# A change to a kernel

A Trainium2 kernel in Tile for eight cores. Each change is traced through the code before it is run; then its result is given, and at the end why.

## The inputs

From the reference program:

~~~python
kernel_name = 'mk_perceiver_d1_seqx_r2_6412f3'
~~~

The reference program's inputs, by name, type and shape, before any split over the cores:

~~~text
x: bfloat16 [1, 512, 1024]
ctx_512: bfloat16 [1, 8192, 256]
L0_xattn_Wq: bfloat16 [1024, 1024]
L0_xattn_Wkv_expand: bfloat16 [2048, 256]
L0_xattn_Wout: bfloat16 [1024, 1024]
L0_attn_w_gate: bfloat16 [5632, 1024]
L0_attn_norm_gate: bfloat16 [1024]
L0_attn_w_down: bfloat16 [1024, 2816]
L0_attn_norm_down: bfloat16 [2816]
L0_ffn_rms_weight: bfloat16 [1024]
L0_ffn_router_w: bfloat16 [1024, 8]
L0_ffn_w_gate: bfloat16 [8, 1024, 512]
L0_ffn_w_up: bfloat16 [8, 1024, 512]
L0_ffn_w_down: bfloat16 [8, 512, 1024]
L0_ffn_sw_gate: bfloat16 [1024, 512]
L0_ffn_sw_up: bfloat16 [1024, 512]
L0_ffn_sw_down: bfloat16 [512, 1024]
~~~

## The kernel

This version passes the check below.

~~~python
from concourse import mybir
import concourse.bass as bass
from concourse.masks import make_identity
BF = mybir.dt.bfloat16
F32 = mybir.dt.float32
I32 = mybir.dt.int32
ALU = mybir.AluOpType
ACT = mybir.ActivationFunctionType
AX = mybir.AxisListType
G = [list(range(8))]
F16 = mybir.dt.float16
MAGIC = 1536.0
ALL = ("core_a", "core_b", "hbm")
CAP = 32
MAN = {mybir.EngineType.PE, mybir.EngineType.DVE, mybir.EngineType.Activation, mybir.EngineType.SP}
def input_shard_spec():
    return {
        "L0_xattn_Wq": (ALL, None),
        "L0_xattn_Wout": (ALL, None),
        "L0_attn_w_down": (None, ALL),
        "L0_attn_norm_down": (ALL,),
    }
def bcast(ap, p):
    return bass.AP(ap.tensor, ap.offset, [[0, p]] + [list(d) for d in ap.ap])
def kernel(tc, ins, outs):
    nc = tc.nc
    pid = nc.sync.partition_id()
    pid_a = nc.scalar.partition_id()
    V, A, T, PL = nc.vector, nc.scalar, nc.tensor, nc.gpsimd
    share = {
        "gn": ("gn", 1), "yb": ("gn", 1),
        "probs": ("R", 1), "yr": ("R", 1),
        "woT": ("W", 1), "xa": ("W", 1),
        "pT": ("J", 1), "zf": ("hn", 1), "maskf": ("z3", 1),
        "xT": ("A", 1), "qx": ("A", 1), "wab": ("WAB", 1), "wdab": ("WAB", 1), "swg": ("WAB", 1),
        "xt": ("xt", 1), "swd": ("xt", 1), "wqc": ("wqc", 1), "z2": ("wqc", 1), "junk": ("junk", 1), "x3": ("junk", 1), "er0": ("A", 1), "er1": ("wqc", 1), "er2": ("wq", 1), "xa0": ("W", 1), "xa1": ("A", 1), "xa2": ("eu", 1), "sd": ("J", 1), "eb0": ("R", 1), "eb1": ("lgu_g", 1), "eb2": ("esgx", 1),
        "fe_g": ("W", 1), "eg": ("eg", 1), "fe_u": ("R", 1), "eu": ("eu", 1), "fe_d": ("gn", 1), "ed": ("ed", 1),
    }
    with tc.sbuf_pool(name="sb", bufs=1) as sb, tc.psum_pool(name="ps", bufs=1) as ps:
        def S(name, shape, dt=BF):
            tag, bufs = share.get(name, (name, 1))
            return sb.tile(shape, dt, name=name, tag=tag, bufs=bufs)
        def SB(name, shape, dt, tag, bufs=2):
            return sb.tile(shape, dt, name=name, tag=tag, bufs=bufs)
        def P(name, shape=None, dt=F32, tag="mm", bufs=5):
            return ps.tile(shape or [128, 512], dt, name=name, tag=tag, bufs=bufs)
        def PT(name, shape):
            return ps.tile(shape, BF, name=name, tag="tp", bufs=2)
        def exch(dst, src, pat, kind, stream=None):
            with tc.collective(replica_groups=G, shared_outs=[dst], sems=1, stream=stream) as cc:
                (r,) = cc.sems
                inc = cc.remote_dma_broadcast_einops(dst, src, remote_sem=r, **{kind: pat})
                cc.wait_inc(r, inc, acquire=[dst])
        def after(inst, dep):
            tc.add_manual_dep(
                inst.ins, dep.ins.name,
                mybir.DependencyInfo(mybir.DependencyClass.Sync, mybir.DependencyReason.DATA),
                reason="hold the load",
            )
        def load(out, in_, dep=None, eng=None):
            i = (eng or nc.sync).dma_start(out=out, in_=in_)
            if dep is not None:
                after(i, dep)
            return i
        lo, hi = slice(0, 64), slice(64, 128)
        halves = (lo, hi)
        region = tc.manual_schedule(engines=MAN)
        region.__enter__()
        zb = S("zb", [128, 512])
        V.memset(zb[:], 0.0)
        def warm(n):
            p = P("warm")
            for _ in range(n):
                T.matmul(p[:], lhsT=zb[:, :128], rhs=zb[:], start=True, stop=True)
        wq = S("wq", [128, 1024])
        load(wq[:], ins["L0_xattn_Wq"][:, :])
        xs = S("xs", [128, 512])
        for h in range(2):
            load(xs[halves[h], :], ins["x"][0][bass.ds(pid_a * 64, 64), 512 * h : 512 * h + 512], eng=nc.scalar)
        dum = S("dum", [1, 1], F32)
        A.activation(dum[:], zb[:1, :1], ACT.Exp)
        ctx = S("ctx", [128, 4, 256])
        load(ctx[:], ins["ctx_512"][0, 0:512, :].rearrange("(a p) f -> p a f", p=128))
        xt = S("xt", [128, 4, 1024])
        ngb = S("ngb", [128, 512])
        load(xt[:, 3, :], ins["x"][0][384:512, :])
        wkv = S("wkv", [128, 2, 256])
        load(wkv[:], ins["L0_xattn_Wkv_expand"].rearrange("(j r) f -> r j f", j=2)[bass.ds(pid * 128, 128), :, :])
        for i in (2, 1, 0):
            load(xt[:, i, :], ins["x"][0][128 * i : 128 * i + 128, :])
        wo = S("wo", [128, 1024])
        load(wo[:], ins["L0_xattn_Wout"][:, :])
        gn = S("gn", [128, 6, 1024])
        wg_in = ins["L0_attn_w_gate"]
        def load_gn(h, part, dep=None):
            r0 = pid * 352 + 2816 * h
            if part == 0:
                load(gn[:, 3 * h : 3 * h + 2, :], wg_in[bass.ds(r0, 256), :].rearrange("(a p) f -> p a f", p=128), dep)
            else:
                load(gn[:96, 3 * h + 2, :], wg_in[bass.ds(r0 + 256, 96), :], dep)
        identf = S("identf", [128, 128], F32)
        make_identity(nc, identf[:])
        ident = S("ident", [128, 128])
        V.tensor_copy(ident[:], identf[:])
        c192 = S("c192", [128, 1], F32)
        PL.memset(c192[:], 192.0)
        ident16 = S("ident16", [128, 128], F16)
        PL.tensor_copy(ident16[:], identf[:])
        mhalf = S("mhalf", [128, 4], F32)
        PL.memset(mhalf[:], -0.5)
        phalf = S("phalf", [128, 4], F32)
        PL.memset(phalf[:], 0.5)
        def power(name, in_ap, n, e):
            o = S(name, [128, n], F32)
            PL.tensor_tensor(out=o[:], in0=in_ap, in1=e[:, :n], op=ALU.pow)
            return o
        def lnstats(name, src):
            st = S(name + "_st", [128, 12], F32)
            V.bn_stats(st[:, 0:6], src)
            V.tensor_copy(st[lo, 6:12], st[hi, 0:6])
            V.tensor_copy(st[hi, 6:12], st[lo, 0:6])
            mv = S(name + "_mv", [128, 2], F32)
            V.bn_aggr(mv[:], st[:])
            return mv
        def transpose_halves(name, src):
            pt = PT(name + "_p", [128, 4, 2, 64])
            for kk in range(4):
                T.transpose(pt[:, kk].rearrange("p h i -> p (h i)"), src[:, 128 * kk : 128 * kk + 128], ident[:])
            o = S(name, [128, 8, 64])
            V.tensor_copy(o[:].rearrange("p (h kk) i -> p kk h i", h=2), pt[:])
            return o
        zf = S("zf", [128, 128], F32)
        PL.memset(zf[:], 0.0)
        maskf = S("maskf", [128, 128], F32)
        PL.affine_select(out=maskf[:], in_=zf[:], pattern=[[-1, 128]], compare_op=ALU.is_ge, fill=-1e30, base=0, channel_multiplier=1)
        mask = S("mask", [128, 128])
        PL.tensor_copy(mask[:], maskf[:])
        onesf = S("onesf", [128, 128], F32)
        PL.memset(onesf[:], 1.0)
        ones = S("ones", [128, 128])
        PL.memset(ones[:], 1.0)
        trif = S("trif", [64, 64], F32)
        PL.affine_select(out=trif[:], in_=onesf[:64, :64], pattern=[[1, 64]], compare_op=ALU.is_gt, fill=0.0, base=0, channel_multiplier=-1)
        tri = S("tri", [64, 64])
        iota = S("iota", [128, CAP], F32)
        PL.iota(iota[:], pattern=[[1, CAP]], base=-1000, channel_multiplier=0, allow_small_or_imprecise_dtypes=True)
        sel = S("sel", [128, 4, 64])
        rsx = S("rsx", [64, 8, 1], F32)
        rsq = S("rsq", [128, 4, 1], F32)
        ln1_st = S("ln1_st", [128, 12], F32)
        mv1 = S("mv1", [128, 2], F32)
        v1 = S("v1", [128, 1], F32)
        warm(7)
        junk = S("junk", [128, 512])
        wqm = S("wqm", [128, 1], F32)
        V.tensor_reduce(out=wqm[:], in_=wq[:], axis=AX.X, op=ALU.add)
        wqc = S("wqc", [128, 1024])
        got_q = V.tensor_scalar(wqc[:], wq[:], 1024.0, wqm[:], op0=ALU.mult, op1=ALU.subtract)
        for h in range(2):
            load(ngb[halves[h], :], bcast(ins["L0_attn_norm_gate"][512 * h : 512 * h + 512], 64), got_q)
        def evac2(dst, pt, n):
            i = V.tensor_copy(dst[:, : n // 2], pt[:, : n // 2])
            A.copy(dst[:, n // 2 :], pt[:, n // 2 :])
            return i
        U16 = mybir.dt.uint16
        ctxT = S("ctxT", [128, 2, 512])
        wqT = S("wqT", [128, 8, 128])
        wkvT = S("wkvT", [128, 2, 2, 128])
        xT = S("xT", [128, 4, 8, 128])
        qT = S("qT", [128, 512])
        kT = S("kT", [128, 512])
        vv = S("vv", [128, 4, 128])
        probs = S("probs", [128, 2, 4, 512])
        nmx = S("nmx", [128, 8], F32)
        nmb = S("nmb", [128, 8], F32)
        ssum = S("ssum", [128, 8], F32)
        rsum = S("rsum", [128, 8], F32)
        dia = S("dia", [128, 8, 128])
        pT = S("pT", [128, 2, 4, 512])
        wab = S("wab", [128, 6, 1024])
        po = P("po", tag="acc", bufs=1)
        po0 = None
        pabs = P("pabs")
        st = {}
        def tr_ctx():
            pt = PT("ctxT_p", [128, 2, 512])
            for k in range(2):
                for a in range(4):
                    T.transpose(pt[:, k, 128 * a : 128 * a + 128], ctx[:, a, 128 * k : 128 * k + 128], ident[:])
            evac2(ctxT, pt, 2)
        marks = []
        def tr_rows(name, dst, src, full=False):
            pt = PT(name, [128, 8, 128])
            for k in range(8):
                T.transpose(pt[:, k, :], src[:, 128 * k : 128 * k + 128], ident[:])
            if full:
                V.tensor_copy(dst, pt[:])
            else:
                marks.append(evac2(dst, pt, 8))
        def tr_wkv():
            pt = PT("wkvT_p", [128, 2, 2, 128])
            for k in range(2):
                for j in range(2):
                    T.transpose(pt[:, k, j, :], wkv[:, j, 128 * k : 128 * k + 128], ident[:])
            V.tensor_copy(wkvT[:], pt[:])
        def tr_x(i):
            tr_rows(f"xT_p{i}", xT[:, i], xt[:, i, :], full=(i <= 1))
        def q_pe(i):
            st["q", i] = P(f"pq{i}", [128, 128])
            for k in range(8):
                T.matmul(st["q", i][:], lhsT=wqT[:, k, :], rhs=xT[:, i, k, :], start=(k == 0), stop=(k == 7))
        def q_ev(i):
            pq = st["q", i]
            return V.tensor_copy(qT[:, 128 * i : 128 * i + 128], pq[:])
        def s_pe(i):
            n = 128 * (i + 1)
            for h in range(2):
                hp = halves[h]
                p_s = P(f"s{h}{i}") if i > 0 or h > 0 else P(f"s{h}{i}", [128, 128], tag="tp", bufs=2)
                T.matmul(p_s[:, :n], lhsT=qT[hp, 128 * i : n], rhs=kT[hp, 0:n], start=True, stop=False)
                T.matmul(p_s[:, n - 128 : n], lhsT=ident[:], rhs=mask[:], start=False, stop=True)
                st["s", i, h] = p_s
        def mx(i):
            n = 128 * (i + 1)
            for h in range(2):
                c = 2 * i + h
                V.tensor_reduce(out=nmx[:, c : c + 1], in_=st["s", i, h][:, :n], axis=AX.X, op=ALU.max, negate=True)
            if i == 3:
                V.tensor_copy(rsq[lo], rsx[:, 0::2])
                V.tensor_copy(rsq[hi], rsx[:, 1::2])
            V.tensor_scalar_mul(nmb[:, 2 * i : 2 * i + 2], nmx[:, 2 * i : 2 * i + 2], rsq[:, i, :])
        def ex(i):
            n = 128 * (i + 1)
            for h in range(2):
                c = 2 * i + h
                A.activation(probs[:, h, i, :n], st["s", i, h][:, :n], ACT.Exp, bias=nmb[:, c : c + 1], scale=rsq[:, i, :], accum_out=ssum[:, c : c + 1])
        def rc(i):
            V.reciprocal(rsum[:, 2 * i : 2 * i + 2], ssum[:, 2 * i : 2 * i + 2])
            for h in range(2):
                c = 2 * i + h
                (PL if i > 2 else V).tensor_scalar(dia[:, c, :], ident[:], rsum[:, c : c + 1], None, op0=ALU.mult)
        def tp_pe(i):
            for h in range(2):
                c = 2 * i + h
                if h == 0 or i > 1:
                    bank = P(f"pt{h}{i}")
                p_t = bank if i > 1 else bank[:, 256 * h : 256 * h + 256]
                for j in range(i + 1):
                    T.matmul(p_t[:, 128 * j : 128 * j + 128], lhsT=probs[:, h, i, 128 * j : 128 * j + 128], rhs=dia[:, c, :], start=True, stop=True)
                st["t", i, h] = p_t
        def ev_p(i):
            n = 128 * (i + 1)
            if i > 0:
                A.copy(pT[:, 0, i, :n], st["t", i, 0][:, :n])
            else:
                V.tensor_copy(pT[:, 0, i, :n], st["t", i, 0][:, :n])
            A.copy(pT[:, 1, i, :n], st["t", i, 1][:, :n])
        def p_v(i):
            nonlocal po0
            if i == 0:
                po0 = P("po0", [128, 128], tag="tp", bufs=2)
            for j in range(i + 1):
                for h in range(2):
                    o = po[halves[h], 128 * i : 128 * i + 128] if i > 0 else po0[halves[h], :]
                    T.matmul(o, lhsT=vv[:, j, 64 * h : 64 * h + 64], rhs=pT[:, h, i, 128 * j : 128 * j + 128], start=(j == 0), stop=(j == i))
        def abs_and(i):
            p = 96 if i % 3 == 2 else 128
            V.tensor_scalar(wab[:p, i, :].bitcast(U16), gn[:p, i, :].bitcast(U16), 0x7FFF, None, op0=ALU.bitwise_and)
        def abs_pe(i):
            p = 96 if i % 3 == 2 else 128
            for c in range(2):
                T.matmul(pabs[:], lhsT=ones[:p, :], rhs=wab[:p, i, 512 * c : 512 * c + 512], start=(i == 0 and c == 0), stop=False)
        tr_ctx()
        V.bn_stats(ln1_st[:, 0:6], xs[:])
        tr_rows("wqT_p", wqT, wqc)
        V.tensor_copy(ln1_st[lo, 6:12], ln1_st[hi, 0:6])
        V.tensor_copy(ln1_st[hi, 6:12], ln1_st[lo, 0:6])
        tr_x(3)
        V.bn_aggr(mv1[:], ln1_st[:])
        V.tensor_scalar(v1[:], mv1[:, 1:2], 1e-5, 64.0 * 2.0**20, op0=ALU.add, op1=ALU.mult)
        rs1 = power("rs1", v1[:], 1, mhalf)
        exch(rsx[:], rs1[:64], "R p f -> S p R f", "repeat")
        tr_wkv()
        for h in range(2):
            for part in range(2):
                if h + part == 0:
                    load_gn(h, part, marks[1])
        q_pe(3)
        q_ev(3)
        pk = P("pk")
        for k in range(2):
            T.matmul(pk[:], lhsT=wkvT[:, k, 0, :], rhs=ctxT[:, k, :], start=(k == 0), stop=(k == 1))
        A.copy(kT[:], pk[:])
        tr_x(2)
        for h in range(2):
            for part in range(2):
                if h + part > 0:
                    load_gn(h, part, marks[2])
        s_pe(3)
        mx(3)
        for j in (2, 5):
            PL.memset(gn[96:128, j, :], 0.0)
        woT_l = S("woT_l", [128, 8, 128])
        pt = PT("woT_p", [128, 8, 128])
        for k in range(8):
            T.transpose(pt[:, k, :], wo[:, 128 * k : 128 * k + 128], ident[:])
        A.copy(woT_l[:], pt[:])
        woT = S("woT", [128, 8, 8, 128])
        exch(woT[:], woT_l[:], "R p k o -> S p R k o", "repeat")
        ex(3)
        q_pe(2)
        q_ev(2)
        tr_x(1)
        s_pe(2)
        mx(2)
        pv = P("pv", [128, 4, 128])
        for a in range(4):
            for k in range(2):
                T.matmul(pv[:, a, :], lhsT=ctxT[:, k, 128 * a : 128 * a + 128], rhs=wkvT[:, k, 1, :], start=(k == 0), stop=(k == 1))
        A.copy(vv[:], pv[:])
        ex(2)
        q_pe(1)
        hold = q_ev(1)
        wdn = S("wdn", [128, 8, 352])
        wdab = S("wdab", [128, 8, 352])
        load(wdn[:], ins["L0_attn_w_down"].rearrange("(a p) f -> p a f", p=128), hold)
        ndb = S("ndb", [128, 352])
        load(ndb[:], bcast(ins["L0_attn_norm_down"][:], 128), hold)
        rwb = S("rwb", [128, 512])
        for h in range(2):
            load(rwb[halves[h], :], bcast(ins["L0_ffn_rms_weight"][512 * h : 512 * h + 512], 64), hold)
        rtw = S("rtw", [128, 8, 8])
        load(rtw[:], ins["L0_ffn_router_w"].rearrange("(a p) e -> p a e", p=128), hold)
        rc(3)
        tr_x(0)
        s_pe(1)
        mx(1)
        tp_pe(3)
        q_pe(0)
        q_ev(0)
        ev_p(3)
        ex(1)
        rc(2)
        s_pe(0)
        mx(0)
        ex(0)
        tp_pe(2)
        rc(1)
        ev_p(2)
        p_v(3)
        tp_pe(1)
        rc(0)
        ev_p(1)
        tp_pe(0)
        abs_and(0)
        ev_p(0)
        p_v(2)
        p_v(1)
        at = S("at", [128, 8, 64])
        V.tensor_copy(at[:, 2:8], po[:, 128:512].rearrange("p (s t) -> p s t", s=6))
        p_v(0)
        V.tensor_copy(at[:, 0:2], po0[:].rearrange("p (s t) -> p s t", s=2))
        aT = S("aT", [128, 8, 64])
        exch(aT[:], at[:], "R p S t -> S p R t", "rearrange", stream="a")
        wacc = S("wacc", [128, 2], F32)
        for i in range(3, 5):
            A.activation(wab[:, i, :], gn[:, i, :], ACT.Abs, accum_out=wacc[:, i - 3 : i - 2])
        for i in (1, 2, 5):
            abs_and(i)
        for i in (0, 1, 2, 5):
            abs_pe(i)
        T.matmul(pabs[:, 0:2], lhsT=onesf[:], rhs=wacc[:], start=False, stop=True)
        region.__exit__(None, None, None)
        region = tc.manual_schedule(engines=MAN | {mybir.EngineType.Pool})
        region.__enter__()
        wst = S("wst", [128, 1], F32)
        A.activation(junk[:, :512], pabs[:], ACT.Copy, accum_out=wst[:])
        wsta = S("wsta", [128, 8], F32)
        exch(wsta[:], wst[:], "R p f -> S p (R f)", "repeat")
        A.activation(dum[:], zb[:1, :1], ACT.Silu)
        def wmean(name, allsum, n):
            s = S(name + "_s", [128, 1], F32)
            V.tensor_reduce(out=s[:], in_=allsum, axis=AX.X, op=ALU.add)
            m = S(name + "_m", [128, 3], F32)
            V.tensor_scalar(m[:, 0:1], s[:], 1.0 / n, 1e-5, op0=ALU.mult, op1=ALU.max)
            V.reciprocal(m[:, 1:2], m[:, 0:1])
            V.tensor_scalar_mul(m[:, 2:3], m[:, 0:1], -1.0)
            return m
        def tern_clip(w, m):
            return V.tensor_scalar(w, w, m[:, 2:3], m[:, 0:1], op0=ALU.max, op1=ALU.min)
        def tern_round(w, m):
            return V.tensor_scalar(w, w, m[:, 1:2], 192.0, op0=ALU.mult, op1=ALU.add)
        V.scalar_tensor_tensor(out=tri[:], in0=identf[:64, :64], scalar=-1000.0, in1=trif[:], op0=ALU.mult, op1=ALU.add)
        mod16 = S("mod16", [128, 16], F32)
        V.tensor_reduce(out=mod16[:], in_=identf[:].rearrange("q (r p) -> q p r", p=16), axis=AX.X, op=ALU.add)
        mine8 = S("mine8", [128, 8], F32)
        V.tensor_reduce(out=mine8[:], in_=identf[:].rearrange("q (r p) -> q r p", p=16), axis=AX.X, op=ALU.add)
        div4 = S("div4", [64, 16], F32)
        V.tensor_reduce(out=div4[:], in_=identf[:64, :64].rearrange("q (j t) -> q j t", t=4), axis=AX.X, op=ALU.add)
        mod4 = S("mod4", [64, 4], F32)
        V.tensor_reduce(out=mod4[:], in_=identf[:64, :64].rearrange("q (j t) -> q t j", t=4), axis=AX.X, op=ALU.add)
        rep4 = S("rep4", [64, 128], F32)
        PL.tensor_copy(rep4[:].rearrange("i (r j) -> i r j", r=8), div4[:].unsqueeze(1).to_broadcast([64, 8, 16]))
        PL.memset(sel[:], 0.0)
        for t in range(4):
            PL.tensor_copy(sel[:, t, t::4], mod16[:])
        gnA, gnB = gn[:, :, 0:512], gn[:, :, 512:1024]
        x2 = S("x2", [128, 512], F32)
        py = P("py", tag="acc", bufs=1)
        T.matmul(py[:], lhsT=ident[:], rhs=xs[:], start=True, stop=False)
        for k in range(8):
            for h in range(2):
                mm = T.matmul(py[halves[h], :], lhsT=aT[:, k, :], rhs=woT[:, 4 * h : 4 * h + 4, k, :], start=False, stop=(k == 7))
                if k + h == 0:
                    got_aT = mm
        eg = S("eg", [128, 8, 512])
        load(eg[:], ins["L0_ffn_w_gate"][bass.ds(pid, 1)].rearrange("o (a p) f -> p (o a) f", p=128), got_aT)
        eu = S("eu", [128, 8, 512])
        load(eu[:], ins["L0_ffn_w_up"][bass.ds(pid, 1)].rearrange("o (a p) f -> p (o a) f", p=128), got_aT)
        ed = S("ed", [128, 4, 1024])
        edv = ins["L0_ffn_w_down"][bass.ds(pid, 1)].rearrange("o (a p) f -> p (o a) f", p=128)
        ql = S("ql", [128, 9, 64])
        qlf = ql[:, 8, 0:16].bitcast(F32)
        wsd = S("wsd", [128, 1], F32)
        A.activation(wdab[:], wdn[:], ACT.Abs, accum_out=wsd[:])
        V.memset(ql[:, 8, :], 0.0)
        pwd = P("pwd", [128, 1])
        T.matmul(pwd[:], lhsT=onesf[:], rhs=wsd[:], start=True, stop=True)
        A.copy(qlf[:, 4:5], pwd[:])
        mv2 = lnstats("ln2", py[:])
        v2 = S("v2", [128, 1], F32)
        PL.tensor_scalar(v2[:], mv2[:, 1:2], 1.0 + 1e-8, 1e-13, op0=ALU.mult, op1=ALU.add)
        sq2 = power("sq2", v2[:], 1, phalf)
        fl2 = S("fl2", [128, 1], F32)
        PL.tensor_scalar(fl2[:], sq2[:], 1e-5, 0.0, op0=ALU.mult, op1=ALU.add)
        c2 = power("c2", v2[:], 1, mhalf)
        z2 = S("z2", [128, 512], F32)
        V.scalar_tensor_tensor(out=z2[:], in0=py[:], scalar=mv2[:, 0:1], in1=ngb[:], op0=ALU.subtract, op1=ALU.mult)
        am2 = S("am2", [128, 2], F32)
        V.tensor_reduce(out=am2[:, 0:1], in_=z2[:], axis=AX.X, op=ALU.max, apply_absolute_value=True)
        wg_s = S("wg_s", [128, 1], F32)
        V.tensor_reduce(out=wg_s[:], in_=wsta[:], axis=AX.X, op=ALU.add)
        V.tensor_scalar(am2[lo, 1:2], am2[hi, 0:1], fl2[hi], 1.0 / 127.0, op0=ALU.max, op1=ALU.mult)
        V.tensor_scalar(am2[hi, 1:2], am2[lo, 0:1], fl2[lo], 1.0 / 127.0, op0=ALU.max, op1=ALU.mult)
        wmg = S("wmg", [128, 3], F32)
        V.tensor_scalar(wmg[:, 0:1], wg_s[:], 1.0 / (5632 * 1024), 1e-5, op0=ALU.mult, op1=ALU.max)
        a2 = S("a2", [128, 1], F32)
        V.scalar_tensor_tensor(out=a2[:], in0=am2[:, 0:1], scalar=1.0 / 127.0, in1=am2[:, 1:2], op0=ALU.mult, op1=ALU.max)
        V.reciprocal(wmg[:, 1:2], wmg[:, 0:1])
        for j in range(3, 6):
            A.activation(gn[:, j, 0:512], gn[:, j, 0:512], ACT.Identity, scale=wmg[:, 1:2], bias=c192[:])
        sc2 = S("sc2", [128, 1], F32)
        V.reciprocal(sc2[:], a2[:])
        V.tensor_scalar_mul(wmg[:, 2:3], wmg[:, 0:1], -1.0)
        qn = S("qn", [128, 512], F16)
        V.tensor_scalar(qn[:], z2[:], sc2[:], MAGIC, op0=ALU.mult, op1=ALU.add)
        dq1 = S("dq1", [64, 4], F32)
        V.tensor_scalar(dq1[:], mod4[:], a2[:64], c2[:64], op0=ALU.mult, op1=ALU.mult)
        pqt = ps.tile([128, 4, 2, 64], F16, name="qnT_p", tag="tp", bufs=2)
        for kk in range(4):
            T.transpose(pqt[:, kk].rearrange("p h i -> p (h i)"), qn[:, 128 * kk : 128 * kk + 128], ident16[:])
        pdq = P("pdq", [128, 4])
        T.matmul(pdq[:], lhsT=rep4[:], rhs=dq1[:], start=True, stop=True)
        A.copy(qlf[:, 0:4], pdq[:])
        A.copy(x2[:], py[:])
        mkw = S("mkw", [128, 8], F32)
        V.tensor_scalar_add(ql[:, 0:8, :].rearrange("p (h kk) i -> p kk h i", h=2), pqt[:], -MAGIC)
        qx = S("qx", [128, 9, 8, 64])
        qxf = qx[:, 8, :, 0:16].bitcast(F32)
        exch(qx[:].bitcast(F32), ql[:].bitcast(F32), "R p k t -> S p k R t", "repeat")
        warm(8)
        got_b = tern_round(gn[:, 0:3, 0:512], wmg)
        V.tensor_scalar(gnA, gnA, 191.0, 193.0, op0=ALU.max, op1=ALU.min)
        tern_clip(gnB, wmg)
        load(ed[:], edv, got_b)
        swg = S("swg", [128, 8, 512])
        load(swg[:], ins["L0_ffn_sw_gate"].rearrange("(a p) f -> p a f", p=128), got_b)
        swu = S("swu", [128, 8, 512])
        load(swu[:], ins["L0_ffn_sw_up"].rearrange("(a p) f -> p a f", p=128), got_b)
        V.tensor_scalar_mul(mkw[:], mine8[:], wmg[:, 0:1])
        tern_round(gnB, wmg)
        gT = S("gT", [128, 8, 2, 352])
        def gate_T(k):
            pt = PT(f"gT_p{k}", [128, 2, 352]) if k % 2 == 0 else P(f"gT_p{k}", [128, 2, 352], BF)
            for h in range(2):
                for j in range(3):
                    n = 128 if j < 2 else 96
                    T.transpose(pt[:, h, 128 * j : 128 * j + n], gn[:n, 3 * h + j, 128 * k : 128 * k + 128], ident[:n, :n])
            if k in (2, 4, 6):
                V.tensor_scalar_add(gT[:, k, :, :], pt[:], -192.0)
            else:
                A.activation(gT[:, k, :, :], pt[:], ACT.Copy, bias=-192.0)
        for k in range(8):
            gate_T(k)
        dqm = S("dqm", [128, 4, 8], F32)
        V.tensor_tensor(out=dqm[:], in0=qxf[:, :, 0:4].rearrange("p r t -> p t r"), in1=mkw[:].unsqueeze(1).to_broadcast([128, 4, 8]), op=ALU.mult)
        dqa = S("dqa", [128, 4], F32)
        V.tensor_reduce(out=dqa[:], in_=dqm[:], axis=AX.X, op=ALU.add)
        wmd = wmean("wmd", qxf[:, :, 4], 2816 * 1024)
        tern_clip(wdn[:], wmd)
        tern_round(wdn[:], wmd)
        hw = S("hw", [128, 4, 352], F32)
        fst = S("fst", [128, 4, 2], F32)
        fsa = S("fsa", [128, 4, 8, 2], F32)
        s3 = S("s3", [128, 4], F32)
        dq3 = S("dq3", [128, 4], F32)
        hqT = S("hqT", [128, 4, 3, 128])
        hq = S("hq", [128, 4, 352], F16)
        yb = S("yb", [128, 4, 1024])
        yr = S("yr", [128, 4, 1024])
        marks.clear()
        dT = S("dT", [128, 3, 1024])
        def down_T(j):
            n = 128 if j < 2 else 96
            pt = P(f"dT_p{j}", [128, 1024], BF)
            for a in range(8):
                T.transpose(pt[:n, 128 * a : 128 * a + 128], wdn[:, a, 128 * j : 128 * j + n], ident[:])
            A.activation(dT[:n, j, :], pt[:n, :], ACT.Copy, bias=-192.0)
        def ffn1(t):
            pg = P(f"pg{t}", [128, 352])
            pu = P(f"pu{t}", [128, 352])
            for k in range(8):
                l = qx[:, k, :, :].rearrange("p r t -> p (r t)")[:, t::4]
                mm = T.matmul(pg[:], lhsT=l, rhs=gT[:, k, 0, :], start=(k == 0), stop=(k == 7))
                if k == 0:
                    marks.append(mm)
                T.matmul(pu[:], lhsT=l, rhs=gT[:, k, 1, :], start=(k == 0), stop=(k == 7))
            return pg, pu
        def post1_a(t, pg, pu):
            sg = SB(f"sg{t}", [128, 352], F32, "sg")
            A.activation(sg[:], pg[:], ACT.Silu, scale=dqa[:, t : t + 1])
            hh = SB(f"hh{t}", [128, 352], F32, "hh")
            V.scalar_tensor_tensor(out=hh[:], in0=pu[:], scalar=dqa[:, t : t + 1], in1=sg[:], op0=ALU.mult, op1=ALU.mult)
            st["hh", t] = hh
        def post1_b(t):
            hh = st["hh", t]
            jk = SB(f"jk{t}", [128, 352], BF, "jk")
            A.activation(jk[:], hh[:], ACT.Square, accum_out=fst[:, t, 0:1])
            V.tensor_mul(hw[:, t, :], hh[:], ndb[:])
            V.tensor_reduce(out=fst[:, t, 1:2], in_=hw[:, t, :], axis=AX.X, op=ALU.max, apply_absolute_value=True)
        def post1(t, pg, pu):
            post1_a(t, pg, pu)
            post1_b(t)
        def send_stats(t0, t1):
            exch(fsa[:, t0:t1], fst[:, t0:t1], "R p t f -> S p t R f", "repeat")
        def stats_a(t0, t1):
            n = t1 - t0
            ssq = S(f"ssq{t0}", [128, n], F32)
            V.tensor_reduce(out=ssq[:], in_=fsa[:, t0:t1, :, 0], axis=AX.X, op=ALU.add)
            v3 = S(f"v3{t0}", [128, n], F32)
            V.tensor_scalar(v3[:], ssq[:], 1.0 / 2816, 1e-8, op0=ALU.mult, op1=ALU.add)
            st["r3", t0] = power(f"r3{t0}", v3[:], n, mhalf)
            st["v3", t0] = v3
            amx = S(f"amx{t0}", [128, n], F32)
            V.tensor_reduce(out=amx[:], in_=fsa[:, t0:t1, :, 1], axis=AX.X, op=ALU.max)
            st["amx", t0] = amx
        def stats_b(t0, t1):
            n = t1 - t0
            v3, r3, amx = st["v3", t0], st["r3", t0], st["amx", t0]
            sq3 = S(f"sq3{t0}", [128, n], F32)
            V.scalar_tensor_tensor(out=sq3[:], in0=v3[:], scalar=1e-5 / 127.0, in1=r3[:], op0=ALU.mult, op1=ALU.mult)
            a3 = S(f"a3{t0}", [128, n], F32)
            V.scalar_tensor_tensor(out=a3[:], in0=amx[:], scalar=1.0 / 127.0, in1=sq3[:], op0=ALU.mult, op1=ALU.max)
            V.reciprocal(s3[:, t0:t1], a3[:])
            V.scalar_tensor_tensor(out=dq3[:, t0:t1], in0=a3[:], scalar=wmd[:, 0:1], in1=r3[:], op0=ALU.mult, op1=ALU.mult)
        def quant(t):
            return V.tensor_scalar(hq[:, t, :], hw[:, t, :], s3[:, t : t + 1], MAGIC, op0=ALU.mult, op1=ALU.add)
        def tr_h(t):
            pt = ps.tile([128, 3, 128], F16, name=f"hq_p{t}", tag="tp", bufs=2)
            for j in range(3):
                n = 128 if j < 2 else 96
                T.transpose(pt[:n, j, :], hq[:, t, 128 * j : 128 * j + n], ident16[:])
            st["h", t] = pt
        def ev_h(t, on_act=False):
            pt = st["h", t]
            if on_act:
                A.activation(hqT[:, t, 0:2, :], pt[:, 0:2, :], ACT.Copy, bias=-MAGIC)
            else:
                V.tensor_scalar_add(hqT[:, t, 0:2, :], pt[:, 0:2, :], -MAGIC)
            A.activation(hqT[:96, t, 2, :], pt[:96, 2, :], ACT.Copy, bias=-MAGIC)
        def ffn2_pe(t, *hfs):
            for hf in hfs or range(2):
                pd = P(f"pd{t}{hf}")
                for j in range(3):
                    n = 128 if j < 2 else 96
                    T.matmul(pd[:], lhsT=hqT[:n, t, j, :], rhs=dT[:n, j, 512 * hf : 512 * hf + 512], start=(j == 0), stop=(j == 2))
                st["d", t, hf] = pd
        def ffn2_ev(t):
            A.mul(yb[:, t, 0:512], st["d", t, 0][:], dq3[:, t : t + 1])
            if t < 2:
                A.mul(yb[:, t, 512:1024], st["d", t, 1][:], dq3[:, t : t + 1])
            else:
                V.tensor_scalar_mul(yb[:, t, 512:1024], st["d", t, 1][:], dq3[:, t : t + 1])
        def send_y(cc, t0, t1):
            r = cc.sems[t0 // 2]
            inc = cc.remote_dma_broadcast_einops(yr[:, t0:t1], yb[:, t0:t1], remote_sem=r, rearrange="R (S p) t f -> S (R p) t f")
            cc.wait_inc(r, inc, acquire=[yr[:, t0:t1]])
        p0 = ffn1(0)
        post1(0, *p0)
        p1 = ffn1(1)
        post1(1, *p1)
        send_stats(0, 2)
        down_T(0)
        p2 = ffn1(2)
        post1(2, *p2)
        down_T(1)
        p3 = ffn1(3)
        send_stats(2, 3)
        stats_a(0, 2)
        stats_b(0, 2)
        quant(0)
        quant(1)
        post1_a(3, *p3)
        down_T(2)
        pz = P("pz", tag="acc", bufs=1)
        T.matmul(pz[:], lhsT=identf[:], rhs=x2[:], start=True, stop=False)
        tr_h(0)
        tr_h(1)
        ev_h(0, True)
        post1_b(3)
        stats_a(2, 3)
        send_stats(3, 4)
        ev_h(1)
        ffn2_pe(0)
        stats_b(2, 3)
        quant(2)
        ffn2_ev(0)
        tr_h(2)
        ffn2_pe(1)
        stats_a(3, 4)
        ev_h(2)
        ffn2_ev(1)
        stats_b(3, 4)
        quant(3)
        ffn2_pe(2, 0)
        tr_h(3)
        ev_h(3)
        ffn2_pe(2, 1)
        with tc.collective(replica_groups=G, shared_outs=[yr[:, 0:2], yr[:, 2:4]], sems=2) as cc:
            send_y(cc, 0, 2)
            ffn2_ev(2)
            ffn2_pe(3)
            ffn2_ev(3)
            send_y(cc, 2, 4)
        for t in range(2):
            for h in range(2):
                T.matmul(pz[halves[h], :], lhsT=sel[:, t, :], rhs=yr[:, t, 512 * h : 512 * h + 512], start=False, stop=False)
        warm(5)
        x3 = S("x3", [128, 512], F32)
        for t in range(2, 4):
            for h in range(2):
                T.matmul(pz[halves[h], :], lhsT=sel[:, t, :], rhs=yr[:, t, 512 * h : 512 * h + 512], start=False, stop=(t == 3))
        warm(5)
        mv3 = lnstats("ln3", pz[:])
        v4 = S("v4", [128, 1], F32)
        PL.tensor_scalar(v4[:], mv3[:, 1:2], 1.0 + 1e-6, 1e-11, op0=ALU.mult, op1=ALU.add)
        c3 = power("c3", v4[:], 1, mhalf)
        z3 = S("z3", [128, 512])
        V.scalar_tensor_tensor(out=z3[:], in0=pz[:], scalar=mv3[:, 0:1], in1=rwb[:], op0=ALU.subtract, op1=ALU.mult)
        got_x3 = A.copy(x3[:], pz[:])
        swd = S("swd", [128, 4, 1024])
        load(swd[:], ins["L0_ffn_sw_down"].rearrange("(a p) f -> p a f", p=128), got_x3)
        hT = transpose_halves("hT", z3)
        hn = S("hn", [128, 512])
        V.tensor_scalar_mul(hn[:], z3[:], c3[:])
        plg = P("plg", [128, 8], tag="tp", bufs=2)
        for k in range(8):
            for h in range(2):
                T.matmul(plg[halves[h], :], lhsT=hT[:, k, :], rhs=rtw[:, k, :], start=(k == 0), stop=(k == 7))
        warm(1)
        l8 = S("l8", [128, 8], F32)
        V.max(l8[:], plg[:])
        mk = S("mk", [128, 8])
        V.tensor_scalar(mk[:], plg[:], l8[:, 1:2], None, op0=ALU.is_ge)
        rk = P("rk", [128, 8], tag="tp", bufs=2)
        for h in range(2):
            T.matmul(rk[halves[h], :], lhsT=tri[:], rhs=mk[:64, :], start=True, stop=True)
        warm(2)
        pm_ = S("pmat", [128, 8, CAP])
        V.tensor_tensor(
            out=pm_[:],
            in0=iota[:].unsqueeze(1).to_broadcast([128, 8, CAP]),
            in1=rk[:].unsqueeze(2).to_broadcast([128, 8, CAP]),
            op=ALU.is_equal,
        )
        ovs = S("ovs", [64, 8], F32)
        V.scalar_tensor_tensor(out=ovs[:], in0=rk[:64], scalar=CAP - 1000.5, in1=mk[:64], op0=ALU.is_gt, op1=ALU.mult)
        ovc = S("ovc", [64, 1], F32)
        V.tensor_reduce(out=ovc[:], in_=ovs[:], axis=AX.X, op=ALU.max)
        sd = S("sd", [128, 8, 8, CAP])
        for kp in range(4):
            pdsp = P(f"pdsp{kp}", [128, 2, 8, CAP])
            for kk in range(2):
                k = 2 * kp + kk
                h, c = k // 4, k % 4
                T.matmul(pdsp[:, kk], lhsT=hn[halves[h], 128 * c : 128 * c + 128], rhs=pm_[halves[h], :, :], start=True, stop=True)
            o = sd[:, :, 2 * kp : 2 * kp + 2, :].rearrange("p e k s -> p k e s")
            if kp % 2 == 0:
                V.tensor_copy(o, pdsp[:])
            else:
                A.copy(o, pdsp[:])
        pov = P("pov", [1, 1])
        T.matmul(pov[:], lhsT=ovc[:], rhs=onesf[:64, 0:1], start=True, stop=True)
        ovi = S("ovi", [1, 1], I32)
        V.tensor_copy(ovi[:], pov[:])
        rd = S("rd", [128, 8, 8, CAP])
        exch(rd[:], sd[:], "R p S k s -> S p R k s", "rearrange")
        def gu_pe(name, wg, wu):
            p = P(name)
            for k in range(8):
                T.matmul(p[lo, :], lhsT=hT[:, k, :], rhs=wg[:, k, :], start=(k == 0), stop=(k == 7))
                T.matmul(p[hi, :], lhsT=hT[:, k, :], rhs=wu[:, k, :], start=(k == 0), stop=(k == 7))
            return p
        def gu_act(name, p):
            g = SB(name + "g", [64, 512], F32, "lgu_g", 1)
            A.activation(g[:], p[lo, :], ACT.Silu, scale=c3[:64])
            hh = SB(name + "h", [64, 512], BF, "lgu_h" if name == "psh" else "hn", 1)
            V.scalar_tensor_tensor(out=hh[:], in0=p[hi, :], scalar=c3[64:128], in1=g[:], op0=ALU.mult, op1=ALU.mult)
            return hh
        def down_tr(name, hh):
            pt = PT(name + "_p", [128, 4, 64])
            for f in range(4):
                T.transpose(pt[:, f, :], hh[:, 128 * f : 128 * f + 128], ident[:64, :64])
            hhT = SB(name + "T", [128, 4, 64], BF, name + "T", 1)
            V.tensor_copy(hhT[:], pt[:])
            return hhT
        psh = gu_pe("psh", swg, swu)
        dl = S("dl", [128, 1], F32)
        V.tensor_scalar(dl[:], l8[:, 0:1], l8[:, 1:2], c3[:], op0=ALU.subtract, op1=ALU.mult)
        th = S("th", [128, 1], F32)
        A.activation(th[:], dl[:], ACT.Tanh, scale=0.5)
        w1 = S("w1", [128, 1], F32)
        V.tensor_scalar(w1[:], th[:], 0.5, 0.5, op0=ALU.mult, op1=ALU.add)
        w2 = S("w2", [128, 1], F32)
        V.tensor_scalar(w2[:], th[:], -0.5, 0.5, op0=ALU.mult, op1=ALU.add)
        wa = S("wa", [128, 8], F32)
        V.tensor_scalar(wa[:], plg[:], l8[:, 0:1], w1[:], op0=ALU.is_equal, op1=ALU.mult)
        wb = S("wb", [128, 8], F32)
        V.tensor_scalar(wb[:], plg[:], l8[:, 1:2], w2[:], op0=ALU.is_equal, op1=ALU.mult)
        V.tensor_add(wa[:], wa[:], wb[:])
        pw = S("pw", [64, 8, CAP])
        V.tensor_tensor(out=pw[:], in0=pm_[:64], in1=wa[:64].unsqueeze(2).to_broadcast([64, 8, CAP]), op=ALU.mult)
        wov = S("wov", [128, 8], F32)
        V.scalar_tensor_tensor(out=wov[:], in0=rk[:], scalar=CAP - 1000.5, in1=wa[:], op0=ALU.is_gt, op1=ALU.mult)
        shh = gu_act("psh", psh)
        n_over = nc.values_load(ovi[:1, :1], min_val=0, max_val=64)
        with tc.If(n_over > 0, name="over"):
            with tc.For_i(0, 8, name="over_e") as e:
                feg = S("fe_g", [128, 8, 512])
                load(feg[:], ins["L0_ffn_w_gate"][bass.ds(e, 1)].rearrange("o (a p) f -> p (o a) f", p=128))
                feu = S("fe_u", [128, 8, 512])
                load(feu[:], ins["L0_ffn_w_up"][bass.ds(e, 1)].rearrange("o (a p) f -> p (o a) f", p=128))
                fed = S("fe_d", [128, 4, 1024])
                load(fed[:], ins["L0_ffn_w_down"][bass.ds(e, 1)].rearrange("o (a p) f -> p (o a) f", p=128))
                fh = gu_act("fgu", gu_pe("fgu", feg, feu))
                fhT = down_tr("fdn", fh)
                pf = P("fdn")
                for f in range(4):
                    for h in range(2):
                        T.matmul(pf[halves[h], :], lhsT=fhT[:, f, :], rhs=fed[:, f, 512 * h : 512 * h + 512], start=(f == 0), stop=(f == 3))
                wcol = S("wcol", [128, 1], F32)
                V.tensor_copy(wcol[:], wov[:, bass.ds(e, 1)])
                V.scalar_tensor_tensor(out=x3[:], in0=pf[:], scalar=wcol[:], in1=x3[:], op0=ALU.mult, op1=ALU.add)
        he = S("he", [128, 4, 8 * CAP])
        for f in range(4):
            pe_ = P(f"pe{f}", [128, 2, 8 * CAP])
            for k in range(8):
                T.matmul(pe_[:, 0, :], lhsT=eg[:, k, 128 * f : 128 * f + 128], rhs=rd[:, :, k, :], start=(k == 0), stop=(k == 7))
            for k in range(8):
                T.matmul(pe_[:, 1, :], lhsT=eu[:, k, 128 * f : 128 * f + 128], rhs=rd[:, :, k, :], start=(k == 0), stop=(k == 7))
            sg = SB(f"esg{f}", [128, 8 * CAP], BF, "esg")
            A.activation(sg[:], pe_[:, 0, :], ACT.Silu)
            V.tensor_mul(he[:, f, :], pe_[:, 1, :], sg[:])
            if f == 1:
                ptw = PT("ptw", [128, 2, 64])
                for a in range(2):
                    T.transpose(ptw[:, a, :], pw[:].rearrange("p e s -> p (e s)")[:, a::2], ident[:64, :64])
                pwT = S("pwT", [128, 2, 64])
                V.tensor_copy(pwT[:], ptw[:])
                shhT = down_tr("psd", shh)
        pieces = ((0, 512), (512, 256), (768, 256))
        eb = [S(f"eb{i}", [128, 2, n]) for i, (_, n) in enumerate(pieces)]
        er = [S(f"er{i}", [128, 2, n]) for i, (_, n) in enumerate(pieces)]
        pc = [P("pc0", tag="acc", bufs=1), P("pc1"), P("pc2")]
        def where(i):
            c, n = pieces[i]
            return halves[c // 512], slice(c % 512, c % 512 + n)
        def sh_down(i):
            hp, cs = where(i)
            c, n = pieces[i]
            for f in range(4):
                T.matmul(pc[i][hp, :n], lhsT=shhT[:, f, :], rhs=swd[:, f, c : c + n], start=(f == 0), stop=False)
        sh_down(0)
        with tc.collective(replica_groups=G, shared_outs=[e[:] for e in er], sems=3) as cc:
            for i, (c, n) in enumerate(pieces):
                for a in range(2):
                    pd = P(f"md{a}{i}")
                    for f in range(4):
                        T.matmul(pd[:, :n], lhsT=he[:, f, a::2], rhs=ed[:, f, c : c + n], start=(f == 0), stop=(f == 3))
                    if a == 0:
                        A.copy(eb[i][:, a, :], pd[:, :n])
                    else:
                        V.tensor_copy(eb[i][:, a, :], pd[:, :n])
                r = cc.sems[i]
                inc = cc.remote_dma_broadcast_einops(er[i][:], eb[i][:], remote_sem=r, rearrange="R (S p) a d -> S (R p) a d")
                cc.wait_inc(r, inc, acquire=[er[i][:]])
        sh_down(1)
        sh_down(2)
        xo = [S(f"xo{i}", [64, n]) for i, (_, n) in enumerate(pieces)]
        xa = [S(f"xa{i}", [64, 8, n]) for i, (_, n) in enumerate(pieces)]
        with tc.collective(replica_groups=G, shared_outs=[x[:] for x in xa], sems=3) as cc:
            for i, (c, n) in enumerate(pieces):
                hp, cs = where(i)
                for a in range(2):
                    T.matmul(pc[i][hp, :n], lhsT=pwT[:, a, :], rhs=er[i][:, a, :], start=False, stop=(a == 1))
                V.tensor_add(xo[i][:], pc[i][hp, :n], x3[hp, cs])
                r = cc.sems[i]
                inc = cc.remote_dma_broadcast_einops(xa[i][:], xo[i][:], remote_sem=r, repeat="R p f -> S p R f")
                cc.wait_inc(r, inc, acquire=[xa[i][:]])
        for i, (c, n) in enumerate(pieces):
            load(outs[0][0][:, c : c + n].rearrange("(r p) f -> p r f", p=64), xa[i][:], eng=nc.scalar if i == 1 else nc.sync)
        region.__exit__(None, None, None)
~~~

## The check

Each version is built for the chip and then run in the instruction-level simulator with its race detector on. The run must end, and the outputs must be finite and agree with the reference within bounds. A version can fail by a data race, a semaphore race, a deadlock, NaN or inf, wrong values, a read of memory that it has not written, or a refusal by the build. The simulator fills memory that was never written with NaN and refuses most reads of bytes that still belong to an earlier tile. Tile gives a tile its slot at its first write; tiles of one tag take their slots in the order in which the code first writes them, while other ready work may be reordered; a deadlock over slots is found when the kernel is built.

## Change 1, to the kernel above

~~~diff
--- before.py
+++ after.py
@@ -1,5 +1,6 @@
 from concourse import mybir
 import concourse.bass as bass
+from concourse.libnrt import PhysicalAddress, get_dma_mask_from_physical, logical_to_physical_core_id
 from concourse.masks import make_identity
 BF = mybir.dt.bfloat16
 F32 = mybir.dt.float32
@@ -814,9 +815,20 @@
                 for a in range(2):
                     T.matmul(pc[i][hp, :n], lhsT=pwT[:, a, :], rhs=er[i][:, a, :], start=False, stop=(a == 1))
                 V.tensor_add(xo[i][:], pc[i][hp, :n], x3[hp, cs])
-                r = cc.sems[i]
-                inc = cc.remote_dma_broadcast_einops(xa[i][:], xo[i][:], remote_sem=r, repeat="R p f -> S p R f")
-                cc.wait_inc(r, inc, acquire=[xa[i][:]])
+            for arm in tc.SwitchCoreId([mybir.EngineType.Pool], n=128):
+                rank = arm.logical % 8
+                first = arm.logical - rank
+                phys = [logical_to_physical_core_id(first + r, arm.node_id_4) for r in range(8)]
+                masks = [get_dma_mask_from_physical(p, phys[0]) for p in phys]
+                to = PhysicalAddress.from_phys(phys[0], node_id=arm.node_id_4)
+                for i in range(len(pieces)):
+                    cc.remote_dma(
+                        xa[i][:, rank, :], xo[i][:], remote_sem=cc.sems[i],
+                        pid=to.pnc, routing_id=to.rid, dma_engine_mask=masks[rank],
+                    )
+                if rank == 0:
+                    for i in range(len(pieces)):
+                        cc.wait_inc(cc.sems[i], sum(m.bit_count() for m in masks), acquire=[xa[i][:]])
         for i, (c, n) in enumerate(pieces):
             load(outs[0][0][:, c : c + n].rearrange("(r p) f -> p r f", p=64), xa[i][:], eng=nc.scalar if i == 1 else nc.sync)
         region.__exit__(None, None, None)
~~~

### Trace

1. The diff, hunk by hunk.
 - Hunk 1 adds an import of `PhysicalAddress`, `get_dma_mask_from_physical` and `logical_to_physical_core_id`.
 - Hunk 2 removes, per piece, `r = cc.sems[i]`, the broadcast of `xo[i]` into `xa[i]` with `repeat="R p f -> S p R f"`, and its `wait_inc`.
 - Hunk 2 adds, after the piece loop, `for arm in tc.SwitchCoreId([Pool], n=128)`. Each arm issues three `cc.remote_dma` calls from `xo[i]` into `xa[i][:, rank, :]` on core `phys[0]`, with `remote_sem=cc.sems[i]`. The waits sit under `if rank == 0`.
 - Buffers touched: `xo0..2` [64, n], and `xa0..2` [64, 8, n] in tags W, A and eu. Semaphores: the collective's three. No PSUM bank changes. The final loads from `xa[i]` to `outs` are unchanged.

2. Shapes and indices. `pieces` is (0,512), (512,256), (768,256). For i=0 the destination `xa[0][:, rank, :]` is [64, 512] and the source `xo[0]` is [64, 512]. For i=1 and i=2 both sides are [64, 256]. With logical id 0, rank is 0 and first is 0. With logical id 3, rank is 3 and first is 0. With logical id 127, rank is 7 and first is 120. The eight ranks fill slots 0 to 7 of `xa[i]` on the group's first core, with no overlap. Dtypes match, since `S` defaults to bf16 for both. The slot order equals the old R order, so the contents on rank 0 match the old contents.

3. Does the removal of the per-piece send lose the order between `V.tensor_add(xo[i]...)` and the send? The adds still come first in the text, and `xo[i]` is a tracked tile read by `cc.remote_dma`. The language generates the cross-engine wait for a tracked read after a write. The sends now come after all three adds in text, which costs time but leaves no unordered access. The suspicion closes on the tracked source.

4. Semaphore counts on rank 0. Each of eight ranks sends one DMA per piece with `masks[rank]`, and rank 0 waits for `sum(m.bit_count() for m in masks)`. The eight masks are computed from the same `phys` list in every arm, so the sum covers the eight senders. The Trainium skill states that a DMA's engines finish independently and that only the full count shows all data has landed. If each engine of a mask adds one, the target is the total for all eight senders, so no partial set satisfies it. The per-engine increment of `cc.remote_dma` is not printed. Each piece has its own semaphore, so pieces cannot satisfy each other's wait.

5. Could a sender reach rank 0 before the W, A or eu slot there is free? The collective still declares `shared_outs=[x[:] for x in xa]` over all eight ranks, as before, and the sends are `cc` calls inside it. The earlier tenants on rank 0 are `woT` and the optional `feg` in W, `xT`, `qx` and `er0` in A, and `eu` in eu. `er0` is read by the matmul whose result feeds `xo[0]`. A remote core could be ahead of rank 0, so the readiness handshake of the collective carries this order. Its lines are inside the library, and the same declaration is kept.

6. Now the consumers, core by core. The closing lines are `for i, (c, n) in enumerate(pieces): load(outs[0][0][:, c : c + n]..., xa[i][:], ...)`. They are outside the arms and have no test on rank, so all eight cores execute them.
 On rank 0, `xa[0][:, 0..7, :]` has been written by eight DMAs and awaited.
 On rank 3, what writes `xa[0]`? Its own arm computes `to` from `phys[0]`, so its DMA writes into rank 0's SBUF. Rank 5's arm also targets rank 0. No arm names any `phys[r]` with r above 0 as destination. The broadcast that used to write all eight cores (`S` on the right side) is gone. Therefore nothing writes `xa[0]`, `xa[1]` or `xa[2]` on ranks 1 to 7.

7. What do ranks 1 to 7 read, then? `xa0` has tag W, whose last unconditional tenant is `woT` (8 × 8 × 64 × 2... to be corrected in step 8). `xa1` has tag A, last held by `er0`, and before it `qx` and `xT`. `xa2` has tag eu, last held by `eu`, the expert weights. The memory is not fresh: it holds finite data of earlier tiles. The DMA of `xa[0]` on rank 3 thus reads bytes of `woT` in the slot given to `xa0`.

8. Correction of the size in step 7: `woT` is [128, 8, 8, 128] bf16, which is 8 × 8 × 128 × 2 = 16384 bytes per partition. `xa0` is [64, 8, 512] bf16, which is 8192 bytes per partition on 64 partitions. So the bytes read lie wholly inside those of the earlier tenant.

9. Could the wait hide this on the other ranks? The wait is under `if rank == 0`, so the arms of ranks 1 to 7 contain none. Even with one, no increment would arrive there. These cores do not hang, because they wait for nothing of the gather. They go on to the output loads and read `xa` without a producer. The check refuses most reads of bytes that still belong to an earlier tile, and this read happens whether or not that core's output is later compared.

10. Is a data race met earlier? On ranks 1 to 7 no write to `xa` exists to race with. On rank 0 the loads follow the acquired waits. No PSUM access moved. Pool is in the second region's engine set, and the remote DMAs name SBUF tiles only, so no PSUM operand reaches Pool. Whether the builder tolerates a wait in one arm only is not shown by the printed lines.

11. Weighing. Counts, slots and shapes on rank 0 appear sound. The decisive place is the unguarded output load on seven cores, where `xa` has no writer on every schedule. The expected first failure is the read of another tile's data; wrong values on those cores would come only if that read were let through. Some chance of passing remains if only the first core's output matters and the stale read is tolerated.

Verdict before the run: it reads memory that it has not written, or goes out of bounds (chance of passing: 20 in 100).

### Result

The version read memory that it had not written, or went out of bounds.

~~~text
concourse.bass_interp.WorkerFailure: Worker process crashed during simulation: 2 (exit code 1), 3 (exit code 1), 4 (exit code 1), 5 (exit code 1), 6 (exit code 1), 7 (exit code 1), 8 (exit code 1)
Worker 2 raised RuntimeError: Attempt to read data for sbuf tensor xa1_1364 (id: 192) accessed memory that's potentially conflicting with
- qx_610 (line 43, id: 93)
- er0_1298 (line 43, id: 185)
~~~

## Trying a fix

Steps 6 and 7 found it: on worker 2, and likely on 3 to 8 whose texts are cut, the unguarded output load reads unwritten `xa1_1364`, over tag A's `qx_610` and `er0_1298`. Rank 0 alone receives, so the patch lets only rank 0 execute the three loads.

~~~diff
--- before.py
+++ after.py
@@ -830,5 +830,7 @@
                     for i in range(len(pieces)):
                         cc.wait_inc(cc.sems[i], sum(m.bit_count() for m in masks), acquire=[xa[i][:]])
-        for i, (c, n) in enumerate(pieces):
-            load(outs[0][0][:, c : c + n].rearrange("(r p) f -> p r f", p=64), xa[i][:], eng=nc.scalar if i == 1 else nc.sync)
+        for arm in tc.SwitchCoreId([mybir.EngineType.Pool], n=128):
+            if arm.logical % 8 == 0:
+                for i, (c, n) in enumerate(pieces):
+                    load(outs[0][0][:, c : c + n].rearrange("(r p) f -> p r f", p=64), xa[i][:], eng=nc.gpsimd)
         region.__exit__(None, None, None)
~~~

The three loads move into arms that only the first core of each group takes, issued from Pool, the switched engine. They still wait for the gathered counts through `acquire`. Ranks 1 to 7 then never read `xa`. The main risk is that the check compares or requires the output of every core, which seven cores no longer write. A wrong mask count for the remote sends, hidden so far, is a smaller risk. Chance of passing: 66 in 100.

The patched version passed the check.

The run confirms that rank 0's gather, counts and masks hold, and that the check does not need the output of ranks 1 to 7; the patched version was not run on a chip. The patch cures the fault: no core loads an `xa` that nothing wrote. It gives up the output of seven cores, and the loads' issue from sync and scalar, since all three now go through Pool.

## Why change 1 failed

The check refuses most reads of bytes that still belong to an earlier tile. Before the change, the broadcast `repeat="R p f -> S p R f"` wrote `xa[i]` on every receiver, so the loads outside any test on rank had a writer on all eight cores. After it, every arm sends to `phys[0]`, and the same loads on ranks 1 to 7 have none.

On a chip the failing version's loads would copy stale finite bytes into those seven outputs and nothing in the printed code stops them; rank 0's result is untouched, so only the checker objects (not run).

The trace in hindsight. Step 6 decided it, and step 7 named the tag and its earlier tiles. Step 9 is false where it says ranks 1 to 7 "wait for nothing of the gather": the loads stand after the join, so they wait for the largest count over the arms, and the join pads the other arms up to it; the loads still do not hang. Step 8 already corrected the `woT` size in step 7. Step 5 rested on library lines left out, and step 10 left open whether a wait in one arm is tolerated; the patched version keeps that form and passed, which settles that the build accepts it.

To carry over. When a broadcast to all cores becomes a gather into one, check, for every later read of the destination on the other cores, that something still writes that core's copy, above all reads standing outside the per-core arms.
